# A change to a kernel

A Trainium2 kernel in raw Bass. Each change is traced through the code before it is run; then its result is given, and at the end why.

## The inputs

From the reference program:

~~~python
kernel_name = 'mk_gps_d2_gnn_r8_18c931'
~~~

The reference program's inputs, by name, type and shape:

~~~text
x: float32 [6250, 256]
src: int32 [100000]
dst: int32 [100000]
edge_weight: float32 [100000]
L0_gnn_W_l: float32 [256, 256]
L0_gnn_b_l: float32 [256]
L0_gnn_W_r: float32 [256, 256]
L0_gnn_b_r: float32 [256]
L0_gnn_att: float32 [8, 32]
L0_gnn_bias: float32 [256]
L0_mix_Wq: float32 [256, 256]
L0_mix_bq: float32 [256]
L0_mix_Wk: float32 [256, 256]
L0_mix_bk: float32 [256]
L0_mix_Wv: float32 [256, 256]
L0_mix_bv: float32 [256]
L0_mix_Wfc: float32 [256, 256]
L0_mix_bfc: float32 [256]
L0_ffn_Wg: float32 [256, 8]
L0_ffn_bg: float32 [8]
L0_ffn_W1: float32 [8, 256, 512]
L0_ffn_b1: float32 [8, 512]
L0_ffn_W2: float32 [8, 512, 256]
L0_ffn_b2: float32 [8, 256]
L1_gnn_W1: float32 [256, 64]
L1_gnn_b1: float32 [64]
L1_gnn_W2: float32 [64, 256]
L1_gnn_b2: float32 [256]
L1_mix_w_qkv: float32 [256, 768]
L1_mix_b_qkv: float32 [768]
L1_mix_kln_g: float32 [32]
L1_mix_kln_b: float32 [32]
L1_mix_vln_g: float32 [32]
L1_mix_vln_b: float32 [32]
L1_mix_w1: float32 [256, 256]
L1_mix_b1: float32 [256]
L1_mix_w2: float32 [256, 256]
L1_mix_b2: float32 [256]
L1_ffn_gate_w: float32 [256, 8]
L1_ffn_gate_b: float32 [8]
L1_ffn_w1: float32 [8, 256, 1024]
L1_ffn_b1: float32 [8, 1024]
L1_ffn_w2: float32 [8, 1024, 256]
L1_ffn_b2: float32 [8, 256]
~~~

## The kernel

This version passes the check below. Parts that the changes do not touch are left out, as marked.

~~~python
from contextlib import ExitStack
import numpy as np
import concourse.bass as bass
from concourse import mybir
ALU = mybir.AluOpType
ACT = mybir.ActivationFunctionType
AX = mybir.AxisListType
F32 = mybir.dt.float32
BF16 = mybir.dt.bfloat16
I32 = mybir.dt.int32
U32 = mybir.dt.uint32
P = 128
N = 6250
D = 256
E = 100000
# ... lines 16 to 18 left out
NB = (N + P - 1) // P
LAST = N - (NB - 1) * P
NP = NB * P
NT = (E + P - 1) // P
EP = NT * P
GS = 8
NG = (NT + NB - 1 + GS - 1) // GS
# ... lines 26 to 31 stand in the diff
CH = P // H
CS = NS // CH
CL = CS * P
# ... lines 35 to 37 left out
MH = 64
NE = 8
F0 = 512
T0 = (2 * N) // P + 1 + NE - 1
T0 += T0 % 2
F1 = 1024
CAP = -(-5 * N // (4 * NE))
# ... lines 45 to 50 stand in the diff
    def did(self, ins):
        ins.then_inc(self.sem, 1)
        self.n += 1
    def sync(self):
        self.eng.wait_ge(self.sem, self.base + self.n)
    def begin(self, per):
        self.first, self.per, self.n = self.base + self.n, per, 0
    def at(self, k):
        self.base, self.n = self.first + k * self.per, 0
    def end(self, steps):
        assert self.n == self.per, (self.n, self.per)
        self.base, self.n = self.first + steps * self.per, 0
def pipeline(eng, count, unroll, *stages):
    stages = [(stage + (count,))[0:3] for stage in stages]
    most = max(lag for lag, _, _ in stages)
    def emit(k):
        for lag, work, n in stages:
            if 0 <= k - lag < n:
                work(k - lag, (k - lag) % unroll, (k - lag) // unroll)
    first = -(-most // unroll) + 1
    last = min(n for _, _, n in stages) // unroll
    if last - first < 2:
        first = last = 0
    for k in range(first * unroll):
        emit(k)
    if last > first:
        with eng.Fori(first, last) as i:
            for j in range(unroll):
                for lag, work, _ in stages:
                    work(i * unroll + (j - lag), (j - lag) % unroll, i + (j - lag) // unroll)
    for k in range(last * unroll, count + most):
        emit(k)
def at_least(k, n):
    return not isinstance(k, int) or k >= n
# ... lines 85 to 90 left out
def edge_steps(nc, m, a):
    with ExitStack() as ctx:
        def sb(name, shape, dt=F32):
            return ctx.enter_context(nc.sbuf_tensor("es_" + name, shape, dt))
        def ps(name):
            return ctx.enter_context(nc.psum_tensor("es_" + name, [P, 512], F32))
        pads = sb("pads", [1, 2, EP - E], I32)
        padw = sb("padw", [1, EP - E])
        ends = sb("ends", [1, 2, NT], I32)
        endb = sb("endb", [1, 2, NT], I32)
        endf = sb("endf", [1, 2, NT])
        zero = sb("zero", [1, NT])
# ... lines 103 to 109 stand in the diff
        cnt = sb("cnt", [P, SJ])
        tsel = sb("tsel", [P, SJ])
        qsel = sb("qsel", [P, SJ])
        breal = sb("breal", [P, SJ])
        boff = sb("boff", [P, SJ])
# ... lines 115 to 120 stand in the diff
        fs = m.big0[:, SPAD:2 * SPAD].rearrange("p (j e) -> p j e", e=P)
        fd = m.big0[:, 2 * SPAD:3 * SPAD].rearrange("p (j e) -> p j e", e=P)
        fl = m.big0[:, 3 * SPAD:4 * SPAD].rearrange("p (j e) -> p j e", e=P)
        bank = [ps(f"bank{i}") for i in range(4)]
        copied, padset = m.sem("es_copied"), m.sem("es_padset")
        padded, endsin, planned = m.sem("es_padded"), m.sem("es_endsin"), m.sem("es_planned")
        spread, spreadback, ioted = m.sem("es_spread"), m.sem("es_spreadback"), m.sem("es_ioted")
        rowsin, stored, floats = m.sem("es_rowsin"), m.sem("es_stored"), m.sem("es_floats")
# ... lines 129 to 134 stand in the diff
        xpad, xin = m.sem("es_xpad"), m.sem("es_xin")
        with nc.Block() as block:
            @block.sync
            def _(sp):
                tiles = a["dst"][0:(NT - 1) * P].rearrange("(t e) -> e t", e=P)
                sp.dma_start(ends[:, 0, 0:NT - 1], tiles[0:1, :], allow_slow_non_contiguous=True).then_inc(endsin, 16)
                sp.dma_start(ends[:, 1, 0:NT - 1], tiles[P - 1:P, :], allow_slow_non_contiguous=True).then_inc(endsin, 16)
                sp.dma_start(ends[:, 0, NT - 1:NT], a["dst"][(NT - 1) * P:(NT - 1) * P + 1].rearrange("(a n) -> a n", a=1)).then_inc(endsin, 16)
                sp.dma_start(m.src_p[0:E].rearrange("(a n) -> a n", a=16), a["src"].rearrange("(a n) -> a n", a=16)).then_inc(copied, 16)
                sp.dma_start(m.dst_p[0:E].rearrange("(a n) -> a n", a=16), a["dst"].rearrange("(a n) -> a n", a=16)).then_inc(copied, 16)
                sp.dma_start(m.w_p[0:E].rearrange("(a n) -> a n", a=16), a["edge_weight"].rearrange("(a n) -> a n", a=16)).then_inc(copied, 16)
                sp.wait_ge(padset, 3)
# ... lines 147 to 159 stand in the diff
                for q in range(4):
                    lo, hi = q * (NB - 1) // 4, (q + 1) * (NB - 1) // 4
                    act.dma_start(x[:, lo:hi, :], a["x"][lo * P:hi * P, :].rearrange("(b p) d -> p b d", p=P)).then_inc(xin, 16)
# ... lines 163 to 165 left out
                for buf in (m.buf0_d, m.buf1_d):
                    rows = buf.shape[0] // P
                    for lo in range(0, rows, ZT):
                        hi = min(rows, lo + ZT)
                        act.dma_start(buf[lo * P:hi * P, :].rearrange("(p b) d -> p (b d)", p=P), zeros[:, 0:(hi - lo) * D]).then_inc(zeroed, 16)
                        n += 16
                act.wait_ge(zeroed, n)
            @block.gpsimd
            def _(pool):
# ... lines 175 to 180 left out
                nc.gpsimd.iota(tio[:, :], [[1, NT]], base=0, channel_multiplier=0,
                               allow_small_or_imprecise_dtypes=True).then_inc(ioted, 1)
                nc.gpsimd.iota(sval[:, :], [[P, SJ]], base=0, channel_multiplier=1,
                               allow_small_or_imprecise_dtypes=True).then_inc(ioted, 1)
                pool.wait_ge(planned, 1)
                pool.wait_ge(copied, 48)
                pool.wait_ge(padded, 48)
                for j in range(SJ):
                    at = bass.IndirectOffsetOnAxis(ap=tidx[:, j:j + 1], axis=0)
                    for rows, table in ((rs, m.src_p), (rd, m.dst_p), (rw, m.w_p)):
                        nc.gpsimd.indirect_dma_start(rows[:, j, :], None, table.rearrange("(t e) -> t e", e=P), at)\
                            .then_inc(rowsin, 16)
            @block.vector
# ... lines 194 to 199 stand in the diff
                nc.vector.memset(pads[:, 1, :], N).then_inc(padset, 1)
                nc.vector.memset(padw[:, :], 1.0).then_inc(padset, 1)
                c.did(nc.vector.memset(zero[:, :], 0.0))
# ... lines 203 to 223 left out
                for j in range(SJ):
                    c.did(nc.vector.tensor_scalar(junk[:, :], bc[:, 0, :], sval[:, j:j + 1], None, ALU.is_le, ALU.add,
                                                  accum_out=cnt[:, j:j + 1]))
                    c.sync()
                c.did(nc.vector.tensor_scalar(tsel[:, :], cnt[:, :], -1.0, None, ALU.add))
                c.sync()
                nc.vector.tensor_copy(tidx[:, :], tsel[:, :]).then_inc(planned, 1)
                for j in range(SJ):
                    c.did(nc.vector.scalar_tensor_tensor(junk[:, :], tio[:, :], tsel[:, j:j + 1], bc[:, 1, :],
                                                         ALU.is_equal, ALU.mult, accum_out=qsel[:, j:j + 1]))
                    c.sync()
                c.did(nc.vector.tensor_tensor(breal[:, :], qsel[:, :], sval[:, :], ALU.add))
                c.sync()
                c.did(nc.vector.tensor_scalar(boff[:, :], breal[:, :], float(P), None, ALU.mult))
# ... lines 238 to 243 stand in the diff
                dve.wait_ge(rowsin, 16 * 3 * SJ)
                nc.vector.tensor_copy(fd[:, :, :], rd[:, :, :]).then_inc(floats, 1)
                nc.vector.tensor_copy(fs[:, :, :], rs[:, :, :]).then_inc(floats, 1)
                dve.wait_ge(floats, 1)
# ... lines 248 to 257 stand in the diff
                for i in range(4):
                    last = nc.tensor.matmul(bank[i][:, 0:ndst], ones[:, :], row[:, i // 2, (i % 2) * ndst:(i % 2 + 1) * ndst],
# ... lines 260 to 268 stand in the diff
                        last = nc.tensor.transpose(bank[q % 4][:, i * P:(i + 1) * P], rows[:, 4 * (q % 2) + i, :], m.ident[:, :])
# ... lines 270 to 275 stand in the diff
    if which == 1:
        act.wait_ge(s_var, 1)
        nc.scalar.activation(m.tmp1[:, :], m.tmp0[:, :], ACT.Sqrt).then_inc(s_std, 1)
# ... lines 279 to 292 left out
def project_nodes(nc, m, a):
    with ExitStack() as ctx:
        def sb(name, shape, dt=F32):
            return ctx.enter_context(nc.sbuf_tensor("pn_" + name, shape, dt))
# ... lines 297 to 311 left out
        bank = [ctx.enter_context(nc.psum_tensor(f"pn_bank{i}", [P, 512], F32)) for i in range(8)]
# ... lines 313 to 316 left out
        s = {n: m.sem("pn_" + n) for n in names}
        xt_stored, xl_stored = [s["xtst0"], s["xtst1"]], [s["xlst0"], s["xlst1"]]
        with nc.Block() as block:
            @block.sync
            def _(sp):
# ... lines 322 to 326 left out
                for out, w in ((bcol[:, 0, :], "L0_gnn_b_l"), (bcol[:, 1, :], "L0_gnn_b_r")):
                    sp.dma_start(out, a[w].rearrange("(c p) -> p c", p=P), allow_slow_non_contiguous=True).then_inc(s["weights"], 16)
                sp.dma_start(attc[:, :], a["L0_gnn_att"].rearrange("h c -> (h c)").rearrange("(c p) -> p c", p=P), allow_slow_non_contiguous=True).then_inc(s["weights"], 16)
# ... lines 330 to 405 left out
            def _(pe):
# ... lines 407 to 424 left out
                def project(k, u, r):
# ... lines 426 to 433 left out
                def gram(k, u, r):
                    rows = LAST if isinstance(k, int) and k == NB - 1 else P
# ... lines 436 to 442 left out
def score_edges(nc, m, a):
    with ExitStack() as ctx:
        def sb(name, shape, dt=F32):
            return ctx.enter_context(nc.sbuf_tensor("se_" + name, shape, dt))
# ... lines 447 to 449 left out
        HS = GS // 2
        idx = sb("idx", [P, 4, HS], U32)
        xj = sb("xj", [P, 2, GS, LW])
        half_of = lambda u: xj[:, u // 2, (u % 2) * HS:(u % 2 + 1) * HS, :]
        oh, identb = sb("oh", [P, 2, GS, P], BF16), sb("identb", [P, P], BF16)
# ... lines 455 to 463 left out
        landed, stored = [s[f"xj{u}"] for u in range(4)], [s[f"st{u}"] for u in range(4)]
        key = m.big1[:, 0:CL]
        table = m.xl_d.rearrange("b p d -> (b p) d")
        with nc.Block() as block:
            @block.gpsimd
            def _(pool):
                def gather(h, u, r):
                    if at_least(h, 4):
                        pool.wait_ge(landed[u], 16 * HS * r)
                        pool.wait_ge(s["z_ready"], 2 * h - 6)
                        pool.wait_ge(stored[u], 16 * r)
                    nc.gpsimd.tensor_copy(idx[:, u, :], m.src[:, bass.ds(h * HS, HS)]).then_inc(s["indexed"], 1)
                    pool.wait_ge(s["indexed"], h + 1)
                    pool.sem_inc(s["issued"], 1)
                    for k in range(HS):
                        nc.gpsimd.indirect_dma_start(half_of(u)[:, k, :], None, table,
                                                     bass.IndirectOffsetOnAxis(ap=idx[:, u, k:k + 1], axis=0)).then_inc(landed[u], 16)
# ... lines 481 to 589 left out
def normalise_edges(nc, m, a):
    with ExitStack() as ctx:
        def sb(name, shape, dt=F32):
            return ctx.enter_context(nc.sbuf_tensor("ne_" + name, shape, dt))
# ... lines 594 to 596 left out
        rows = sb("rows", [1, 6, P])
        bank = [ctx.enter_context(nc.psum_tensor(f"ne_bank{i}", [P, 512], F32)) for i in range(4)]
# ... lines 599 to 672 left out
                    V.tensor_copy(v if forward else v[:, :, ::-1], hc(rows[:, 1, :])).then_inc(s["rows"], 1)
# ... lines 674 to 716 left out
def aggregate_edges(nc, m, a):
    with ExitStack() as ctx:
        def sb(name, shape, dt=F32):
            return ctx.enter_context(nc.sbuf_tensor("ae_" + name, shape, dt))
        v = sb("v", [P, 3, GS, AW])
        oh = sb("oh", [P, 2, GS, P])
        bank = [ctx.enter_context(nc.psum_tensor(f"ae_bank{i}", [P, 512], F32)) for i in range(8)]
# ... lines 724 to 727 left out
        landed = [s["in0"], s["in1"], s["in2"]]
# ... lines 729 to 735 left out
        with nc.Block() as block:
# ... lines 737 to 783 left out
                        V.tensor_tensor(to, to, bank[k][:, 0:AW], ALU.add).then_inc(s["added"], 1)
# ... lines 785 to 788 left out
            def _(pe):
                def total(g, w, r):
                    pe.wait_ge(s["oh_ready"], g + 1)
                    pe.wait_ge(s["ex_ready"], g + 1)
                    pe.wait_ge(s["low_ready"], g + 1)
                    for k in range(GS):
                        if k == LOW:
                            pe.wait_ge(s["high_ready"], g + 1)
                        if at_least(g, 1):
                            pe.wait_ge(s["added"], GS * (g - 1) + k + 1)
                        nc.tensor.matmul(bank[k][:, 0:AW], oh[:, w % 2, k, :], v[:, w % 3, k, :], start=True, stop=True)\
                            .then_inc(s["summed"], 1)
# ... lines 801 to 803 left out
def of_block(t, k):
    return t[:, bass.ds(k, 1), :].rearrange("p a d -> p (a d)")
# ... lines 806 to 824 left out
def finish_attention(nc, m, a):
    with ExitStack() as ctx:
        def sb(name, shape, dt=F32):
            return ctx.enter_context(nc.sbuf_tensor("fa_" + name, shape, dt))
# ... lines 829 to 839 left out
        bank = [ctx.enter_context(nc.psum_tensor(f"fa_bank{i}", [P, 512], F32)) for i in range(6)]
        s = {n: m.sem("fa_" + n) for n in ("weights masked sums_made sums_back a_made a_back kv_made t1_made t1_back m0_made m0_back x0 x1 x2 x3 xt0 xt1 xt2 xt3 xb_ready mixed "
                                           "ga_ready gb_ready res_ready sqrt_in sqrt chain stat").split()}
        x_in, xt_in = [s[f"x{u}"] for u in range(4)], [s[f"xt{u}"] for u in range(4)]
        with nc.Block() as block:
            @block.sync
            def _(sp):
# ... lines 847 to 850 left out
                sp.dma_start(bq[:, :], a["L0_mix_bq"].rearrange("(c p) -> p c", p=P), allow_slow_non_contiguous=True).then_inc(s["weights"], 16)
                sp.dma_start(bias[:, :], a["L0_gnn_bias"].partition_broadcast(P)).then_inc(s["weights"], 16)
                sp.dma_start(bfc[:, :], a["L0_mix_bfc"].partition_broadcast(P)).then_inc(s["weights"], 16)
                def load(k, u, r):
# ... lines 855 to 861 left out
                    sp.dma_start(xt[:, u, :], block_rows(m.xnt_d, k)).then_inc(xt_in[u], 16)
# ... lines 863 to 882 left out
            def _(dve):
# ... lines 884 to 934 left out
                def stats(k, u, r):
                    dve.wait_ge(s["res_ready"], k + 1)
                    V.bn_stats(of_block(m.st, k), m.acc[:, bass.ds(k, 1), 0:D].rearrange("p a d -> p (a d)")).then_inc(s["stat"], 1)
# ... lines 938 to 943 left out
            def _(pe):
# ... lines 945 to 976 left out
                def mix(k, u, r):
                    pe.wait_ge(xt_in[u], 16 * (r + 1))
# ... lines 979 to 985 left out
def top_one(V, c, m, score, mask, best, cand):
# ... lines 987 to 989 left out
    c.did(V.tensor_tensor(cand, score, best[:, :].unsqueeze(2).to_broadcast([P, NB, NE]), ALU.is_equal))
    c.sync()
    c.did(V.tensor_tensor(cand, cand, e8, ALU.mult))
    c.sync()
    c.did(V.tensor_reduce(m.tmp1[:, :], cand, AX.X, ALU.min))
# ... lines 995 to 997 left out
def route(nc, m, a, layer):
    with ExitStack() as ctx:
        def sb(name, shape, dt=F32):
            return ctx.enter_context(nc.sbuf_tensor(f"r{layer}_" + name, shape, dt))
        wg, bg = sb("wg", [P, KC, NE]), sb("bg", [P, NE])
# ... lines 1003 to 1010 stand in the diff
        sf = sb("sf", [P, 2, NB])
        disp = sb("disp", [P, 2, 7, D])
        didx = sb("didx", [P, 2, 2, 7], U32)
        bank = [ctx.enter_context(nc.psum_tensor(f"r{layer}_bank{i}", [P, 512], F32)) for i in range(8)]
        s = {n: m.sem(f"r{layer}_" + n) for n in ("weights masks var std xn_ready xt_made xt_ready g_made g_back counted "
                                                  "totals chain l_in exped slots d_ready indexed issued sent0 sent1 experts").split()}
# ... lines 1017 to 1022 left out
        with nc.Block() as block:
# ... lines 1024 to 1029 left out
            def _(pool):
                nc.gpsimd.memset(tri[:, :], 1.0).then_inc(s["masks"], 1)
                nc.gpsimd.memset(valid[:, :], 1.0).then_inc(s["masks"], 1)
                nc.gpsimd.memset(notfirst[:, :, :], 1.0).then_inc(s["masks"], 1)
# ... lines 1034 to 1043 left out
                def dispatch(g, u, r):
                    if at_least(g, 2):
                        pool.wait_ge(sent[u], 16 * 7 * pairs * r)
                    for e in range(pairs):
                        nc.gpsimd.tensor_copy(didx[:, u, e, :], m.slots[:, e, bass.ds(g * 7, 7)]).then_inc(s["indexed"], 1)
                    pool.wait_ge(s["d_ready"], 7 * g + 7)
                    pool.sem_inc(s["issued"], 1)
                    pool.wait_ge(s["indexed"], pairs * (g + 1))
                    pool.sem_inc(s["issued"], 1)
# ... lines 1053 to 1061 left out
            def _(dve):
# ... lines 1063 to 1071 left out
                def gate(k, u, r):
                    dve.wait_ge(s["g_made"], k + 1)
                    V.tensor_tensor(of_block(score, k), bank[4 + u % 2][:, 0:NE], bg[:, :], ALU.add).then_inc(s["g_back"], 1)
# ... lines 1075 to 1214 left out
def experts0(nc, m, a):
    with ExitStack() as ctx:
        def sb(name, shape, dt=F32):
            return ctx.enter_context(nc.sbuf_tensor("e0_" + name, shape, dt))
# ... lines 1219 to 1223 left out
        bank = [ctx.enter_context(nc.psum_tensor(f"e0_bank{i}", [P, 512], F32)) for i in range(8)]
# ... lines 1225 to 1228 left out
        with nc.Block() as block:
# ... lines 1230 to 1282 left out
            def _(pe):
# ... lines 1284 to 1291 left out
                def up(j, u, r):
# ... lines 1293 to 1310 left out
                def down(j, u, r):
# ... lines 1312 to 1322 left out
def combine_and_project(nc, m, a):
    with ExitStack() as ctx:
        def sb(name, shape, dt=F32):
            return ctx.enter_context(nc.sbuf_tensor("cp_" + name, shape, dt))
        G = 7
        NGR = NB // G
        idx = sb("idx", [P, 2, 2, G], U32)
# ... lines 1330 to 1332 left out
        bank = [ctx.enter_context(nc.psum_tensor(f"cp_bank{i}", [P, 512], F32)) for i in range(6)]
        s = {n: m.sem("cp_" + n) for n in ("indexed issued y0 y1 used stat chain weights var std xn_ready xt_made xt_ready "
# ... lines 1335 to 1338 left out
        with nc.Block() as block:
            @block.gpsimd
            def _(pool):
                def gather(g, u, r):
                    if at_least(g, 2):
                        pool.wait_ge(y_in[u], 16 * G * 2 * r)
                        pool.wait_ge(s["used"], g - 1)
                    for e in range(2):
                        nc.gpsimd.tensor_copy(idx[:, u, e, :], m.back[:, e, bass.ds(g * G, G)]).then_inc(s["indexed"], 1)
                    pool.wait_ge(s["indexed"], 2 * (g + 1))
                    pool.sem_inc(s["issued"], 1)
                    for i in range(G):
                        for e in range(2):
                            nc.gpsimd.indirect_dma_start(y[:, u, e, i, :], None, m.y0_d,
                                                         bass.IndirectOffsetOnAxis(ap=idx[:, u, e, i:i + 1], axis=0))\
                                .then_inc(y_in[u], 16)
                pipeline(pool, NGR, 2, (0, gather))
            @block.sync
            def _(sp):
                sp.dma_start(w1[:, :, :], a["L1_gnn_W1"].rearrange("(c p) n -> p c n", p=P)).then_inc(s["weights"], 16)
                def store(g, u, r):
# ... lines 1360 to 1362 left out
                    sp.dma_start(m.t_d[bass.ds(g * G, G)].rearrange("b p n -> p b n"), m.table[:, bass.ds(g * G, G), :])\
                        .then_inc(s["stored"], 16)
                pipeline(sp, NGR, 2, (0, store))
                sp.wait_ge(s["xt_stored"], 16 * NGR)
                sp.wait_ge(s["stored"], 16 * NGR)
# ... lines 1368 to 1427 left out
            def _(pe):
# ... lines 1429 to 1436 left out
                def project(g, i):
# ... lines 1438 to 1443 left out
                    for q in range(KC):
                        last = nc.tensor.matmul(bank[4 + i % 2][:, 0:MH], xt[:, i, q * P:(q + 1) * P], w1[:, q, :],
                                                start=(q == 0), stop=(q == KC - 1))
                    last.then_inc(s["h_made"], 1)
                def work(g, u, r):
                    for i in range(G + 2):
                        if i < G:
                            turn(g, i)
                        if i >= 2:
                            project(g, i - 2)
                pe.wait_ge(s["weights"], 16)
                pipeline(pe, NGR, 2, (0, work))
def convolve(nc, m, a, which):
    with ExitStack() as ctx:
# ... lines 1458 to 1468 stand in the diff
            wkv, bkv = sb("wkv", [P, KC, 2, H, HC]), sb("bkv", [P, 2, H, HC])
            wmean, bmean = sb("wmean", [P, KC, 2, H]), sb("bmean", [P, 2, H])
            kvb, sq = sb("kvb", [P, 2, H, HC]), sb("sq", [P, 2, H, HC])
            var, std, rstd = sb("var", [P, 2, H]), sb("std", [P, 2, H]), sb("rstd", [P, 2, H])
            kn, vn = sb("kn", [P, KC, P + 1]), sb("vn", [P, D])
            s.update({n: m.sem("v0_" + n) for n in ("chain centred kv_made kvb_ready squared summed16 var_ready std_ready rstd_ready "
                                                    "kn_ready kv_used").split()})
            mixed = s["kv_made"]
        else:
            w2, b2 = sb("w2", [P, KC, D]), sb("b2", [P, D])
            ht, xb = sb("ht", [P, KC, P]), sb("xb", [P, D])
            s.update({n: m.sem("v1_" + n) for n in "ht_made ht_ready out_made xn_ready xb_ready mixed res_ready".split()})
            mixed = s["ht_made"]
# ... lines 1482 to 1501 stand in the diff
                    w = a["L1_mix_w_qkv"].rearrange("(c p) (h t d) -> c t p h d", p=P, h=H, t=3)
                    b = a["L1_mix_b_qkv"].rearrange("(h t d) -> t h d", h=H, t=3)
                    for t in range(2):
# ... lines 1505 to 1510 left out
                def load(k, u, r):
                    if at_least(k, 1):
                        sp.wait_ge(mixed, k)
                    sp.dma_start(xt[:, :], block_rows(m.xnt_d, k)).then_inc(s["xt_in"], 16)
                pipeline(sp, NB, 1, (0, load))
            @block.vector
            def _(dve):
                V = nc.vector
                V.memset(m.agg[:, :, :], 0.0).then_inc(s["zeroed"], 1)
                dve.wait_ge(s["zeroed"], 1)
# ... lines 1521 to 1531 left out
                def one_hot(g, u):
                    if at_least(g, 2):
                        dve.wait_ge(s["summed"], g - 1)
                    V.tensor_tensor(oh[:, u, :, :], m.iota[:, :].unsqueeze(1).to_broadcast([P, GS, P]),
                                    m.dl[:, bass.ds(g * GS, GS)].unsqueeze(2).to_broadcast([P, GS, P]),
                                    ALU.is_equal).then_inc(s["oh_ready"], 1)
                def add(g, u):
                    dve.wait_ge(s["summed"], g + 1)
                    blocks = blocks_of(nc, m, mybir.EngineType.DVE, g * GS, GS)
                    for k in range(GS):
                        t = g * GS + k
                        if at_least(t, 1):
                            dve.wait_ge(s["added"], t)
                        V.tensor_tensor(of_block(m.agg, blocks[k]), of_block(m.agg, blocks[k]), bank[u][:, k * MH:(k + 1) * MH],
                                        ALU.add).then_inc(s["added"], 1)
# ... lines 1547 to 1595 left out
            def _(act):
# ... lines 1597 to 1613 left out
                if which == 0:
                    pipeline(act, NB, 1, (1, root), (0, square))
                else:
# ... lines 1617 to 1629 stand in the diff
                    pe.wait_ge(s["xt_in"], 16 * (k + 1))
                    if at_least(k, 1):
                        pe.wait_ge(s["kvb_ready"], k)
# ... lines 1633 to 1636 left out
                def sum_kv(k, u, r):
                    rows_ = LAST if isinstance(k, int) and k == NB - 1 else P
                    first, final = isinstance(k, int) and k == 0, isinstance(k, int) and k == NB - 1
# ... lines 1640 to 1646 left out
                def up(k, u, r):
                    pe.wait_ge(s["xt_in"], 16 * (k + 1))
# ... lines 1649 to 1655 left out
                def down(k, u, r):
                    pe.wait_ge(s["ht_ready"], k + 1)
                    if at_least(k, 1):
                        pe.wait_ge(s["mixed"], k)
                    for q in range(KC):
                        last = nc.tensor.matmul(bank[3][:, 0:D], ht[:, q, :], w2[:, q, :], start=(q == 0), stop=(q == KC - 1))
                    last.then_inc(s["out_made"], 1)
# ... lines 1663 to 1672 stand in the diff
    with ExitStack() as ctx:
        def sb(name, shape, dt=F32):
            return ctx.enter_context(nc.sbuf_tensor("fm_" + name, shape, dt))
        b1row = sb("b1row", [P, MH])
# ... lines 1677 to 1681 left out
        s = {n: m.sem("fm_" + n) for n in "weights chain table stored kvt t_made t_back m_made".split()}
# ... lines 1683 to 1685 left out
        with nc.Block() as block:
            @block.sync
            def _(sp):
# ... lines 1689 to 1694 left out
                for h in range(P // HC):
                    o = slice(h * HC, (h + 1) * HC)
                    for out, v in ((vg, "L1_mix_vln_g"), (vb, "L1_mix_vln_b")):
                        sp.dma_start(out[o, :], a[v].rearrange("(p c) -> p c", c=1), allow_slow_non_contiguous=True).then_inc(s["weights"], 16)
                sp.dma_start(b1[:, :], a["L1_mix_b1"].rearrange("(c p) -> p c", p=P), allow_slow_non_contiguous=True).then_inc(s["weights"], 16)
                for h in range(H):
                    p0 = h * HC % P
                    sp.dma_start(bq[p0:p0 + HC, h * HC // P:h * HC // P + 1],
                                 a["L1_mix_b_qkv"][3 * h * HC:(3 * h + 1) * HC].rearrange("(p c) -> p c", c=1),
                                 allow_slow_non_contiguous=True).then_inc(s["weights"], 16)
                sp.wait_ge(s["table"], 1)
                sp.dma_start(m.t_d.rearrange("b p n -> p b n"), m.table[:, :, :]).then_inc(s["stored"], 16)
                sp.wait_ge(s["stored"], 16)
            @block.vector
            def _(dve):
# ... lines 1710 to 1733 left out
                V.scalar_tensor_tensor(m.table[:, :, :], m.agg[:, :, :], 0.0, dinv, ALU.max, ALU.mult).then_inc(s["table"], 1)
# ... lines 1735 to 1758 left out
def finish_convolution(nc, m, a):
    with ExitStack() as ctx:
        def sb(name, shape, dt=F32):
            return ctx.enter_context(nc.sbuf_tensor("fc_" + name, shape, dt))
        w2, ut, us = sb("w2", [MH + 1, D]), sb("ut", [MH + 1, 4, P]), sb("us", [P, 4, MH])
        bank = [ctx.enter_context(nc.psum_tensor(f"fc_bank{i}", [P, 512], F32)) for i in range(6)]
        s = {n: m.sem("fc_" + n) for n in "weights chain ones u_ready ut_made ut_ready made res_ready stat".split()}
        with nc.Block() as block:
            @block.sync
            def _(sp):
                sp.dma_start(w2[0:MH, :], a["L1_gnn_W2"]).then_inc(s["weights"], 16)
                sp.dma_start(w2[MH:MH + 1, :], a["L1_gnn_b2"].rearrange("(a n) -> a n", a=1)).then_inc(s["weights"], 16)
            @block.vector
            def _(dve):
                V, c = nc.vector, Chain(dve, s["chain"])
                V.memset(ut[MH:MH + 1, :, :], 1.0).then_inc(s["ones"], 1)
                c.did(V.tensor_tensor(m.agg[:, :, :], m.agg[:, :, :], m.table[:, :, :], ALU.add))
                c.sync()
                def scale(k, u, r):
                    if at_least(k, 4):
                        dve.wait_ge(s["ut_made"], k - 3)
                    V.tensor_scalar(us[:, u, :], of_block(m.agg, k), m.dinv[:, bass.ds(k, 1)], None, ALU.mult).then_inc(s["u_ready"], 1)
# ... lines 1781 to 1784 left out
                def stats(k, u, r):
                    dve.wait_ge(s["res_ready"], k + 1)
                    V.bn_stats(of_block(m.st, k), of_block(m.acc, k)[:, 0:D]).then_inc(s["stat"], 1)
                pipeline(dve, NB, 4, (0, scale), (5, finish), (6, stats))
            @block.scalar
            def _(act):
                def evacuate(k, u, r):
# ... lines 1792 to 1794 left out
                    nc.scalar.copy(ut[0:MH, u, :], bank[u][0:MH, 0:P]).then_inc(s["ut_ready"], 1)
                pipeline(act, NB, 4, (0, evacuate))
            @block.tensor
            def _(pe):
                def turn(k, u, r):
# ... lines 1800 to 1802 left out
                    nc.tensor.matmul(bank[u][0:MH, 0:P], us[:, u, :], m.ident[:, :], start=True, stop=True).then_inc(s["ut_made"], 1)
                def project(k, u, r):
# ... lines 1805 to 1819 left out
def experts1(nc, m, a):
    with ExitStack() as ctx:
        def sb(name, shape, dt=F32):
            return ctx.enter_context(nc.sbuf_tensor("e1_" + name, shape, dt))
# ... lines 1824 to 1832 left out
        bank = [ctx.enter_context(nc.psum_tensor(f"e1_bank{i}", [P, 512], F32)) for i in range(8)]
# ... lines 1834 to 1836 left out
        with nc.Block() as block:
            @block.sync
            def _(sp):
# ... lines 1840 to 1843 left out
                def load(j, v, r):
# ... lines 1845 to 1847 left out
                    if v % 2 == 0 and at_least(j, 4):
                        u, e = v // 2, 2 * r + v // 2
                        sp.wait_ge(s["down"], j - 2)
# ... lines 1851 to 1857 left out
            def _(dve):
# ... lines 1859 to 1869 left out
                def finish(j, v, r):
# ... lines 1871 to 1873 left out
                    for t in range(UT):
                        dve.wait_ge(s["y_made"], UT * j + t + 1)
                        V.tensor_tensor(y[:, t, :], y_ps[(UT * v + t) % 2][:, 0:D], of_block(b2, e), ALU.add).then_inc(s["y_ready"], 1)
# ... lines 1877 to 1879 left out
            def _(act):
                def relu(j, v, r):
                    if at_least(j, 1):
                        act.wait_ge(s["down"], j)
# ... lines 1884 to 1890 left out
            def _(pe):
# ... lines 1892 to 1899 left out
                def up(j, v, r):
# ... lines 1901 to 1911 left out
                def down(j, v, r):
# ... lines 1913 to 1921 left out
                    nc.tensor.transpose(xt_ps[0][0:1, 0:P], m.ident[:, 0:1], m.ident[:, :]).then_inc(s["down"], 1)
                pipeline(pe, NU, 4, (1, up), (0, turn), (1, down))
def combine_experts1(nc, m, a):
    with ExitStack() as ctx:
        def sb(name, shape, dt=F32):
            return ctx.enter_context(nc.sbuf_tensor("c1_" + name, shape, dt))
        G = 7
        NGR = NB // G
        idx = sb("idx", [P, 2, G], U32)
        y = sb("y", [P, 2, G, D])
        consts, bad = sb("consts", [P, 3]), sb("bad", [P, 3, G, D], mybir.dt.uint8)
        s = {n: m.sem("c1_" + n) for n in "indexed issued y0 y1 used chain out0 out1".split()}
        y_in, out_done = [s["y0"], s["y1"]], [s["out0"], s["out1"]]
        with nc.Block() as block:
            @block.gpsimd
            def _(pool):
                def gather(g, u, r):
                    if at_least(g, 2):
                        pool.wait_ge(y_in[u], 16 * G * r)
                        pool.wait_ge(s["used"], g - 1)
                        pool.wait_ge(out_done[u], 16 * r)
                    nc.gpsimd.tensor_copy(idx[:, u, :], m.back[:, 0, bass.ds(g * G, G)]).then_inc(s["indexed"], 1)
                    pool.wait_ge(s["indexed"], g + 1)
                    pool.sem_inc(s["issued"], 1)
                    for i in range(G):
                        nc.gpsimd.indirect_dma_start(y[:, u, i, :], None, m.y1_d,
                                                     bass.IndirectOffsetOnAxis(ap=idx[:, u, i:i + 1], axis=0)).then_inc(y_in[u], 16)
                pipeline(pool, NGR, 2, (0, gather))
            @block.vector
            def _(dve):
# ... lines 1952 to 1957 left out
                def combine(g, u, r):
# ... lines 1959 to 1966 left out
                    for i in range(3):
                        c.sync()
                        dve.sem_inc(s["issued"], 1)
# ... lines 1970 to 1987 left out
def memory(nc, ctx):
    m = Chip()
    def sb(name, shape, dt=F32):
        return ctx.enter_context(nc.sbuf_tensor(name, shape, dt))
    def dram(name, shape, dt=F32):
        return nc.dram_tensor(name, shape, dt).ap()
    m.live = []
    def sem(name):
        m.live.append(nc.alloc_semaphore(name=name))
        return m.live[-1]
    m.sem = sem
    m.src_p, m.dst_p, m.w_p = dram("src_p", [EP], I32), dram("dst_p", [EP], I32), dram("w_p", [EP])
# ... lines 2000 to 2008 stand in the diff
    m.slots, m.back, m.etab = sb("slots", [P, 2, NB], U32), sb("back", [P, 2, NB], U32), sb("etab", [1, T0], I32)
    m.xj_d = dram("xj_d", [2 * NG, P, GS // 2 * LW])
    m.ex = sb("ex", [P, NS * H])
# ... lines 2012 to 2017 left out
    m.notfirst = gram[:, 0:NE * NB].rearrange("p (e b) -> p e b", e=NE)
    m.t_d = dram("t_d", [NB, P, MH])
    m.m2, m.c2 = sb("m2", [P, KC, D]), sb("c2", [P, KC])
    m.big0, m.big1 = sb("big0", [P, 2 * CL]), sb("big1", [P, 2 * CL + 8])
    m.table = m.big0[:, 0:NB * MH].rearrange("p (b n) -> p b n", n=MH)
# ... lines 2023 to 2041 left out
        for which in range(2):
# ... lines 2043 to 2069 left out
~~~

## The check

Each version is built for the chip and then run in the instruction-level simulator with its race detector on. The run must end, and the outputs must be finite and agree with the reference within bounds. A version can fail by a data race, a semaphore race, a deadlock, NaN or inf, wrong values, a read of memory that it has not written, or a refusal by the build. The simulator fills memory that was never written with NaN and refuses most reads of bytes that still belong to an earlier tile.

## Change 1, to the kernel above

~~~diff
--- before.py
+++ after.py
@@ -26,6 +26,9 @@
 NG += NG % 2
 NS = NG * GS
 SJ = (NS + P - 1) // P
+TJ = (NT + P - 1) // P
+TG = (NT + GS - 1) // GS
+RING = 96
 SPAD = SJ * P
 LW = D + H
 AW = D + H + 2
@@ -45,6 +48,7 @@
 CT = (CAP + P - 1) // P
 FMAX = 3.4028234e38
 assert NS % CH == 0 and LAST < P and NB % 7 == 0
+assert RING % GS == 0 and 2 * NB * NE <= NS and 2 * NB * MH + RING * MH <= 2 * CL and TG == 2 * NB and NG > TG
 class Chain:
     def __init__(self, eng, sem):
         self.eng, self.sem, self.base, self.n, self.first = eng, sem, 0, 0, 0
@@ -103,7 +107,7 @@
         inc = sb("inc", [1, NT])
         row = sb("row", [1, 2, NT])
         ones = sb("ones", [1, P])
-        bc = sb("bc", [P, 2, NT])
+        bc = m.big0[:, 5 * SPAD:5 * SPAD + 2 * NT].rearrange("p (a t) -> p a t", a=2)
         tio = m.ex[:, 0:NT]
         junk = m.ex[:, NT:2 * NT]
         sval = sb("sval", [P, SJ])
@@ -115,6 +119,9 @@
         bcl = sb("bcl", [P, SJ])
         bint = sb("bint", [P, SJ], I32)
         tidx = sb("tidx", [P, SJ], U32)
+        ssel, sint = sb("ssel", [P, SJ]), sb("sint", [P, SJ], I32)
+        ts = sb("ts", [P, TJ, P], I32)
+        tsf = m.big0[:, 4 * SPAD:4 * SPAD + TJ * P].rearrange("p (j e) -> p j e", e=P)
         rs = sb("rs", [P, SJ, P], I32)
         rd = sb("rd", [P, SJ, P], I32)
         rw = m.big0[:, 0:SPAD].rearrange("p (j e) -> p j e", e=P)
@@ -129,6 +136,7 @@
         turned, turnedback, chain = m.sem("es_turned"), m.sem("es_turnedback"), m.sem("es_chain")
         identset = m.sem("es_identset")
         zeroset, zeroed = m.sem("es_zeroset"), m.sem("es_zeroed")
+        tilesin, tilesf = m.sem("es_tilesin"), m.sem("es_tilesf")
         ndst, ZT = NT // 2, 16
         zeros = m.ex[:, 2 * NT:2 * NT + ZT * D]
         x = m.big1[:, 0:NB * D].rearrange("p (b d) -> p b d", d=D)
@@ -147,13 +155,20 @@
                 sp.dma_start(m.src_p[E:EP].rearrange("(a n) -> a n", a=1), pads[:, 0, :]).then_inc(padded, 16)
                 sp.dma_start(m.dst_p[E:EP].rearrange("(a n) -> a n", a=1), pads[:, 1, :]).then_inc(padded, 16)
                 sp.dma_start(m.w_p[E:EP].rearrange("(a n) -> a n", a=1), padw[:, :]).then_inc(padded, 16)
+                sp.wait_ge(copied, 48)
+                sp.wait_ge(padded, 48)
+                sp.dma_start(ts[:, 0:TJ - 1, :], m.src_p[0:(TJ - 1) * P * P].rearrange("(j p e) -> p j e", p=P, e=P)).then_inc(tilesin, 16)
+                sp.dma_start(ts[0:NT - (TJ - 1) * P, TJ - 1, :], m.src_p[(TJ - 1) * P * P:EP].rearrange("(p e) -> p e", e=P)).then_inc(tilesin, 16)
                 sp.wait_ge(planned, 2)
                 sp.dma_start(m.btab_d.rearrange("(j p) -> p j", p=P), bint[:, :], allow_slow_non_contiguous=True).then_inc(stored, 16)
                 sp.wait_ge(floats, 1)
                 sp.dma_start(m.key_d.rearrange("(j p) e -> p j e", p=P), fd[:, :, :]).then_inc(stored, 16)
-                sp.wait_ge(stored, 32)
-                sp.dma_start(m.btab[:, :], m.btab_d.rearrange("(a n) -> a n", a=1)).then_inc(stored, 16)
+                sp.wait_ge(planned, 3)
+                sp.dma_start(m.stab_d.rearrange("(j p) -> p j", p=P), sint[:, :], allow_slow_non_contiguous=True).then_inc(stored, 16)
                 sp.wait_ge(stored, 48)
+                sp.dma_start(m.btab, m.btab_d[0:NS].rearrange("(a n) -> a n", a=1)).then_inc(stored, 16)
+                sp.dma_start(m.stab, m.stab_d[0:NS].rearrange("(a n) -> a n", a=1)).then_inc(stored, 16)
+                sp.wait_ge(stored, 80)
             @block.scalar
             def _(act):
                 act.wait_ge(xpad, 1)
@@ -194,6 +209,7 @@
             def _(dve):
                 c = Chain(dve, chain)
                 nc.vector.memset(zeros, 0.0).then_inc(zeroset, 1)
+                nc.vector.memset(tsf[:, TJ - 1, :], 0.0).then_inc(tilesf, 1)
                 nc.vector.memset(x[:, NB - 1, :], 0.0).then_inc(xpad, 1)
                 c.did(nc.vector.memset(ends[:, 1, NT - 1:NT], N))
                 nc.vector.memset(pads[:, 0, :], 0).then_inc(padset, 1)
@@ -238,6 +254,18 @@
                 c.did(nc.vector.tensor_scalar(bcl[:, :], breal[:, :], float(NB - 1), None, ALU.min))
                 c.sync()
                 nc.vector.tensor_copy(bint[:, :], bcl[:, :]).then_inc(planned, 1)
+                c.did(nc.vector.tensor_copy(ssel[:, :], tsel[:, :]))
+                for i in range(1, -(-NT // RING)):
+                    c.sync()
+                    c.did(nc.vector.tensor_scalar(cnt[:, :], tsel[:, :], float(i * RING), float(-RING), ALU.is_ge, ALU.mult))
+                    c.sync()
+                    c.did(nc.vector.tensor_tensor(ssel[:, :], ssel[:, :], cnt[:, :], ALU.add))
+                c.sync()
+                nc.vector.tensor_copy(sint[:, :], ssel[:, :]).then_inc(planned, 1)
+                dve.wait_ge(tilesin, 32)
+                dve.wait_ge(tilesf, 1)
+                nc.vector.tensor_copy(tsf[:, 0:TJ - 1, :], ts[:, 0:TJ - 1, :]).then_inc(tilesf, 1)
+                nc.vector.tensor_copy(tsf[0:NT - (TJ - 1) * P, TJ - 1, :], ts[0:NT - (TJ - 1) * P, TJ - 1, :]).then_inc(tilesf, 1)
                 dve.wait_ge(xin, 16 * 5)
                 for b in range(NB):
                     nc.vector.bn_stats(m.st[:, b, :], x[:, b, :])
@@ -248,10 +276,11 @@
                 for j in range(SJ):
                     ins = nc.vector.tensor_scalar(fl[:, j, :], fd[:, j, :], boff[:, j:j + 1], None, ALU.subtract)
                 ins.then_inc(floats, 1)
-                for q, (out, w) in enumerate(((m.src, 4), (m.src, 3), (m.dl, 4), (m.dl, 3), (m.w, 4), (m.w, 3))):
+                for q, (out, w) in enumerate(((m.src, 4), (m.src, 3), (m.dl, 4), (m.dl, 3), (m.w, 4), (m.w, 3), (m.srct, 4), (m.srct, 3))):
                     dve.wait_ge(turned, q + 1)
                     o = 4 * P * (q % 2)
-                    nc.vector.tensor_copy(out[:, o:o + w * P], bank[q % 4][:, 0:w * P]).then_inc(turnedback, 1)
+                    w = min(w * P, (NT if q >= 6 else NS) - o)
+                    nc.vector.tensor_copy(out[:, o:o + w], bank[q % 4][:, 0:w]).then_inc(turnedback, 1)
             @block.tensor
             def _(pe):
                 pe.wait_ge(spread, 1)
@@ -260,9 +289,10 @@
                                             start=True, stop=True)
                 last.then_inc(spreadback, 1)
                 pe.wait_ge(floats, 3)
+                pe.wait_ge(tilesf, 3)
                 pe.wait_ge(ioted, 4)
-                for q in range(6):
-                    rows = (fs, fl, rw)[q // 2]
+                for q in range(8):
+                    rows = (fs, fl, rw, tsf)[q // 2]
                     if q >= 4:
                         pe.wait_ge(turnedback, q - 3)
                     for i in range(4 if q % 2 == 0 else SJ - 4):
@@ -270,6 +300,8 @@
                     last.then_inc(turned, 1)
 def blocks_of(nc, m, engine, step, n):
     return nc.values_load_multi_w_load_instructions(m.btab[0:1, bass.ds(step, n)], engines=(engine,), min_val=0, max_val=NB - 1)[1]
+def slots_of(nc, m, engine, step, n):
+    return nc.values_load_multi_w_load_instructions(m.stab[0:1, bass.ds(step, n)], engines=(engine,), min_val=0, max_val=RING - 1)[1]
 def experts_of(nc, m, engine, tile, n):
     return nc.values_load_multi_w_load_instructions(m.etab[0:1, bass.ds(tile, n)], engines=(engine,), min_val=0, max_val=NE - 1)[1]
 def finish_stats(dve, act, which, nc, m, st, c, s_var, s_std):
@@ -1003,8 +1035,9 @@
         xn, xt = sb("xn", [P, 4, D]), sb("xt", [P, 4, D])
         score = sb("score", [P, NB, NE])
         mask1, mask2, both = sb("mask1", [P, NB, NE]), sb("mask2", [P, NB, NE]), sb("both", [P, NB, NE])
-        cand, tot, incl = sb("cand", [P, NB, NE]), sb("tot", [P, NE, NB]), sb("incl", [P, NE, NB])
-        slot, notfirst = sb("slot", [P, NB, NE]), m.notfirst
+        tot, incl, notfirst = sb("tot", [P, NE, NB]), sb("incl", [P, NE, NB]), m.notfirst
+        cand = m.w[:, 0:NB * NE].rearrange("p (b e) -> p b e", e=NE)
+        slot = m.w[:, NB * NE:2 * NB * NE].rearrange("p (b e) -> p b e", e=NE)
         valid, best, tri = sb("valid", [P, NB]), sb("best", [P, NB]), sb("tri", [P, P])
         base, tiles, tint = sb("base", [P, NE]), sb("tiles", [P, NE]), sb("tint", [P, NE], I32)
         trow = sb("trow", [1, T0])
@@ -1458,11 +1491,11 @@
         def sb(name, shape, dt=F32):
             return ctx.enter_context(nc.sbuf_tensor(f"v{which}_" + name, shape, dt))
         NR = NG // 2
-        idx, rows = sb("idx", [P, 4, GS], U32), sb("rows", [P, 2, GS, MH])
+        rows = m.big0[:, 2 * NB * MH:2 * NB * MH + RING * MH].rearrange("p (r n) -> p r n", n=MH)
         oh = sb("oh", [P, 2, GS, P])
         xt = sb("xt", [P, D])
         bank = [ctx.enter_context(nc.psum_tensor(f"v{which}_bank{i}", [P, 512], F32)) for i in range(8)]
-        s = {n: m.sem(f"v{which}_" + n) for n in "indexed issued in0 in1 oh_ready summed added zeroed xt_in weights".split()}
+        s = {n: m.sem(f"v{which}_" + n) for n in "in0 in1 oh_ready summed added zeroed xt_in weights".split()}
         landed = [s["in0"], s["in1"]]
         table = m.t_d.rearrange("b p n -> (b p) n")
         if which == 0:
@@ -1482,20 +1515,14 @@
         with nc.Block() as block:
             @block.gpsimd
             def _(pool):
-                def copy_indices(g, w, r):
-                    if at_least(g, 4):
-                        pool.wait_ge(landed[w % 2], 16 * GS * (2 * r + w // 2 - 1))
-                    nc.gpsimd.tensor_copy(idx[:, w, :], m.src[:, bass.ds(g * GS, GS)]).then_inc(s["indexed"], 1)
-                def gather(g, w, r):
-                    u = w % 2
-                    if at_least(g, 2):
-                        pool.wait_ge(s["summed"], g - 1)
-                    pool.wait_ge(s["indexed"], g + 1)
-                    pool.sem_inc(s["issued"], 1)
-                    for k in range(GS):
-                        nc.gpsimd.indirect_dma_start(rows[:, u, k, :], None, table,
-                                                     bass.IndirectOffsetOnAxis(ap=idx[:, w, k:k + 1], axis=0)).then_inc(landed[u], 16)
-                pipeline(pool, NG, 4, (0, copy_indices), (1, gather))
+                for g in range(TG):
+                    if g >= 2:
+                        pool.wait_ge(landed[g % 2], 16 * GS * (g // 2))
+                    if g + NB // GS + 2 > RING // GS:
+                        pool.wait_ge(s["summed"], g + NB // GS + 2 - RING // GS)
+                    for t in range(g * GS, min((g + 1) * GS, NT)):
+                        nc.gpsimd.indirect_dma_start(rows[:, t % RING, :], None, table,
+                                                     bass.IndirectOffsetOnAxis(ap=m.srct[:, t:t + 1], axis=0)).then_inc(landed[g % 2], 16)
             @block.sync
             def _(sp):
                 if which == 0:
@@ -1617,13 +1644,20 @@
                     pipeline(act, NB, 1, (0, gelu))
             @block.tensor
             def _(pe):
+                def arrived(k, u, r):
+                    pe.wait_ge(landed[0], 16 * GS * (k + 1))
+                def arrived_odd(k, u, r):
+                    if isinstance(k, int) and k == NB - 1:
+                        pe.wait_ge(landed[1], 16 * (GS * k + NT - (TG - 1) * GS))
+                    else:
+                        pe.wait_ge(landed[1], 16 * GS * (k + 1))
                 def total(g, u):
                     pe.wait_ge(s["oh_ready"], g + 1)
-                    pe.wait_ge(landed[u], 16 * GS * ((g - u) // 2 + 1))
                     if at_least(g, 2):
                         pe.wait_ge(s["added"], GS * (g - 1))
+                    at = slots_of(nc, m, mybir.EngineType.PE, g * GS, GS)
                     for k in range(GS):
-                        last = nc.tensor.matmul(bank[u][:, k * MH:(k + 1) * MH], oh[:, u, k, :], rows[:, u, k, :],
+                        last = nc.tensor.matmul(bank[u][:, k * MH:(k + 1) * MH], oh[:, u, k, :], of_block(rows, at[k]),
                                                 start=True, stop=True)
                     last.then_inc(s["summed"], 1)
                 def project(k, u, r):
@@ -1663,10 +1697,10 @@
                 even, odd = (0, lambda k, u, r: total(2 * k, 0)), (0, lambda k, u, r: total(2 * k + 1, 1))
                 if which == 0:
                     pe.wait_ge(s["centred"], 1)
-                    pipeline(pe, NR, 1, even, (2, sum_kv, NB), (0, project, NB), odd)
+                    pipeline(pe, NR, 1, (0, arrived, NB), even, (2, sum_kv, NB), (0, project, NB), (0, arrived_odd, NB), odd)
                 else:
                     pe.wait_ge(s["weights"], 32)
-                    pipeline(pe, NR, 1, even, (1, down, NB), (0, up, NB), odd)
+                    pipeline(pe, NR, 1, (0, arrived, NB), even, (1, down, NB), (0, up, NB), (0, arrived_odd, NB), odd)
         if which == 0:
             fold_mixer(nc, m, a, bank)
 def fold_mixer(nc, m, a, bank):
@@ -2000,9 +2034,12 @@
     m.btab_d, m.key_d = dram("btab_d", [SPAD], I32), dram("key_d", [SPAD, P])
     m.xnt_d, m.xl_d = dram("xnt_d", [NB, P, D]), dram("xl_d", [NB, P, LW])
     m.ident, m.iota, m.ones = sb("ident", [P, P]), sb("iota", [P, P]), sb("ones", [P, P])
-    m.btab = sb("btab", [1, SPAD], I32)
-    m.src, m.dl = sb("src_steps", [P, SPAD], U32), sb("dl_steps", [P, SPAD])
-    m.w = sb("w_steps", [P, SPAD])
+    tabs = sb("tabs", [2, NS], I32)
+    m.btab, m.stab = tabs[0:1, :], tabs[1:2, :]
+    m.src, m.dl = sb("src_steps", [P, NS], U32), sb("dl_steps", [P, NS])
+    m.w = sb("w_steps", [P, NS])
+    m.srct = sb("src_tiles", [P, NT], U32)
+    m.stab_d = dram("stab_d", [SPAD], I32)
     m.buf0_d, m.y0_d = dram("buf0_d", [T0 * P, D]), dram("y0_d", [T0 * P, D])
     m.buf1_d, m.y1_d = dram("buf1_d", [NE * CT * P, D]), dram("y1_d", [NE * CT * P, D])
     m.dinv, m.prob, m.st, m.e8 = sb("dinv", [P, NB]), sb("prob", [P, NB]), sb("st", [P, NB, 6]), sb("e8", [P, NE])
~~~

### Trace

1. The diff, hunk by hunk.
- Constants `TJ`, `TG`, `RING` and one assert.
- `bc` moves into `m.big0` at `5 * SPAD`. New `ssel`, `sint`, `ts`; `tsf` sits in `m.big0` at `4 * SPAD`. New semaphores `tilesin`, `tilesf`.
- Sync queue: two loads of `ts`, a store to `stab_d`, loads of `m.btab` and `m.stab`; `stored` now ends at 80.
- Vector: a memset of `tsf`, the chain forming `ssel`, copies into `tsf`, and two more evacuations into `m.srct`.
- Tensor: eight transpose groups instead of six, over four banks.
- `slots_of` reads `m.stab`.
- `route`: `cand` and `slot` lie in `m.w`.
- `convolve`: `rows` becomes a ring of 96 tiles in `m.big0`. The gather goes by tile, index copies and `indexed`/`issued` go away, and PE gets stages `arrived` and `arrived_odd`.
- `memory`: `tabs`, narrower `src`, `dl`, `w`; new `srct`, `stab_d`.

2. Constants. N = 6250 gives NB = 49. E = 100000 gives NT = 782 and EP = 100096. NG = 837 // 8 = 104, NS = 832, SJ = 7, SPAD = 896. TJ = 909 // 128 = 7 and TG = 789 // 8 = 98 = 2 * 49. `x` needs 49 * 256 = 12544 columns of `big1`, which fits H = 8: CH = 16, CS = 52, CL = 6656, 2 * CL = 13312. The assert needs 6272 + 6144 = 12416 columns, and 784 <= 832. All its terms hold.

3. `big0` in `edge_steps`. `rw`, `fs`, `fd`, `fl` take columns 0 to 3584, `tsf` 3584 to 4480, `bc` 4480 to 6044. No overlap, and all lie below 13312.

4. `ts` loads. Sync waits `copied` 48 and `padded` 48, so `src_p` has landed. The first load covers 6 * 16384 = 98304 words; the second covers 1792 = 14 * 128 words onto 14 partitions. Vector waits `tilesin` 32, the full count of both. Could sync block vector? The `ts` loads are issued before `sp.wait_ge(planned, 2)`, so no cycle arises.

5. `tsf`. The memset raises `tilesf` to 1 and vector waits for that before overwriting partitions 0 to 13 of slot 6. The copies make it 3, and PE waits for 3. Partitions 14 to 127 of slot 6 hold zeros, so the transpose reads no unwritten bytes.

6. `ssel`. The loop runs i = 1 to 8, each time subtracting 96 where `tsel >= 96 * i`. Tile 781 gives 781 - 768 = 13. Each write of `cnt` and each update of `ssel` has a `c.sync()` between. The result lies in 0 to 95.

7. Tables. The stores raise `stored` to 48, and the loads then wait for 48, which is all three stores complete. The loads raise it to 80 before the block ends. `stab` starts on partition 1 and is read only by register loads; the Trainium skill does not state a limit for that, and no printed builder line refuses it.

8. Transposes. q = 6 uses bank 2 after `turnedback` 3, so q = 2 has been copied; q = 7 uses bank 3 after 4. The widths for `srct` are 512 and min(384, 270) = 270, total 782. For the narrowed step tables they are 512 and 320, total 832. These are right.

9. `m.w` in `route`. The convolution's printed `one_hot` and `total` use `dl`, `oh` and `rows`, not `m.w`. Other uses may sit in left-out lines; nothing printed reads the weights after the first `route`.

10. Ring reuse in `convolve`. Tile group g overwrites group g - 12. The last tile of that group is 8g - 89, and its last step is at most 48 later, 8g - 41, in step group g - 6. Pool waits `summed` >= g + 8 - 12 = g - 4, meaning step groups up to g - 5 are done. This is safe, with one group to spare. The first such wait is g = 5, for 1.

11. Gather counts. Group g adds 8 * 16 = 128 to `landed[g % 2]`. Pool waits for 128 * (g // 2) before reusing a semaphore, so one group is in flight on each. This agrees with the Trainium skill on DMA, which asks for one semaphore per in-flight slot. The last group, g = 97, covers tiles 776 to 781: `range(g * GS, min((g + 1) * GS, NT))` has only 6 tiles. So `landed[1]` ends at 16 * (8 * 48 + 6) = 16 * 390 = 6240, while `landed[0]` ends at 128 * 49 = 6272.

12. PE's first trips. k = 0: `arrived` waits `landed[0]` >= 128, `total(0)` reads tiles up to 7, `arrived_odd` waits `landed[1]` >= 128, `total(1)` reads tiles up to 15. A step never needs a tile above its own index, so each wait is sufficient. A middle trip, k = 20, waits for 2688 on both, met by groups 40 and 41. Pool at g = 41 needs `summed` 37, which PE has supplied by then. No cycle there.

13. PE's last trip of the arrival stages. Does k = 48 reach `arrived_odd` as a Python integer? The special count depends on `isinstance(k, int) and k == NB - 1`. In `pipeline`, `last = min(n for _, _, n in stages) // unroll` is 49 // 1 = 49. For `which == 0` the greatest lag is 2, so `first` is 3; `last - first` is 46, and the dynamic loop stays.

14. The loop is `with eng.Fori(first, last) as i`, and the unrolled tail begins at `range(last * unroll, count + most)`, k = 49. So the loop must cover 3 to 48. Inside it, `work(i * unroll + (j - lag), ...)` gives a lag-0 stage the loop value `i`, not an integer. The emitted branch is therefore `pe.wait_ge(landed[1], 16 * GS * (k + 1))`, and at i = 48 it asks for 128 * 49 = 6272. The integer branch is never emitted: in the tail, `emit(49)` tests `0 <= k - lag < n` with n = 49 and skips the stage.

15. Can `landed[1]` still reach 6272? The only printed increments on it are the gathers, ending at 6240. It is short by 32, the two absent tiles. PE stops at this wait for ever, `total(97)` never runs, and vector's `add` waits on `summed`. Correcting any thought that the existing idiom covers this: `sum_kv` has the same test at lag 2, and its k = 48 falls at pipeline step 50, in the integer tail. The new stage has lag 0. With `which == 1`, `first` is 2 and the same loop covers 48.

16. Remaining places. `landed[0]` at i = 48 asks for 6272 and gets it. Persistent growth is small (`srct` adds 3128 bytes, the narrower tables give back about 1 KiB), while `bc` and the old `rows` leave SBUF; the total cannot be formed.

17. Weighing. Ring reuse, table loads and evacuations close. The shortfall of 32 on `landed[1]` is independent of schedule and is met in the first `convolve`. The forecast is a hang in the PE stream at the last odd arrival wait.

Verdict before the run: it deadlocks (chance of passing: 4 in 100).

### Result

The version deadlocked.

~~~text
DeadlockException: Deadlock detected!
simulate(): machine quiescent with 5 timeline(s) still parked — deadlock:
  The program has branches, so an instruction said to be still to come may never run.
  Core 0: PE is stuck at I-17117 (RegisterAlu, just before kernel.py:304): v0_in1 (Sem101) is 6240 and must be >= 6272. Everything found on this core that adds to it has run; PL I-13962 (DMACopy, kernel.py:1524) is the last in program order.
  Core 0: PL is stuck at I-18181 (EventSemaphore, just after kernel.py:1524): barrier_Pool_Activation_PE_DVE_SP_gather (Sem96) is 1 and must be >= 4. PE I-18174 (Drain, just before kernel.py:1781) would add 1, but comes 251 instructions after I-17117, where PE is stuck; 46 more instructions would add to it.
  Core 0: ACT is stuck at I-16018 (EventSemaphore, just before kernel.py:1628): v0_var_ready (Sem114) is 48 and must be >= 49. DVE I-15049 (TensorScalarPtr, kernel.py:1580) would add 1, but comes 35 instructions after I-14900, where DVE is stuck.
  Core 0: SP is stuck at I-18179 (EventSemaphore, just before kernel.py:1728): barrier_Pool_Activation_PE_DVE_SP_release (Sem97) is 0 and must be >= 1. PL I-18182 (EventSemaphore) would add 4, but comes 1 instruction after I-18181, where PL is stuck; 11 more instructions would add to it.
  Core 0: DVE is stuck at I-14900 (TensorLoad, kernel.py:302): v0_summed (Sem103) is 97 and must be >= 98. PE I-17097 (Matmult, kernel.py:1660) adds 1 on each pass of its loop, and PE is stuck in that loop at I-17117; 7 more instructions would add to it.
~~~

## Trying a fix

Steps 11, 14 and 15 found this: PE waits for `v0_in1` 6272 while Pool's gathers end at 6240. Full gathers in the last group supply the missing 32; tiles 782 and 783 repeat index column 781, so `arrived_odd` needs one count under either loop form.

~~~diff
--- before.py
+++ after.py
@@ -1521,7 +1521,8 @@
                     if g + NB // GS + 2 > RING // GS:
                         pool.wait_ge(s["summed"], g + NB // GS + 2 - RING // GS)
-                    for t in range(g * GS, min((g + 1) * GS, NT)):
+                    for t in range(g * GS, (g + 1) * GS):
+                        col = min(t, NT - 1)
                         nc.gpsimd.indirect_dma_start(rows[:, t % RING, :], None, table,
-                                                     bass.IndirectOffsetOnAxis(ap=m.srct[:, t:t + 1], axis=0)).then_inc(landed[g % 2], 16)
+                                                     bass.IndirectOffsetOnAxis(ap=m.srct[:, col:col + 1], axis=0)).then_inc(landed[g % 2], 16)
             @block.sync
             def _(sp):
@@ -1648,8 +1649,5 @@
                     pe.wait_ge(landed[0], 16 * GS * (k + 1))
                 def arrived_odd(k, u, r):
-                    if isinstance(k, int) and k == NB - 1:
-                        pe.wait_ge(landed[1], 16 * (GS * k + NT - (TG - 1) * GS))
-                    else:
-                        pe.wait_ge(landed[1], 16 * GS * (k + 1))
+                    pe.wait_ge(landed[1], 16 * GS * (k + 1))
                 def total(g, u):
                     pe.wait_ge(s["oh_ready"], g + 1)
~~~

Both arrival semaphores now end at 128 * 49 = 6272, the count PE asks for. The two extra gathers write ring slots 14 and 15, which held tiles 686 and 687; their last steps lie in step group 91 at most, and Pool waits for `summed` 93 before group 97. Slot 13, with tile 781, is untouched. The remaining risk is a later fault in the second `convolve` or the second `route`, which the first run never reached. Chance of passing: 85 in 100.

The patched version passed the check.

The run confirms that full gathers in the last group end the hang, and that neither `convolve` hid a second fault from the check; the patched version was not run on a chip. The patch cures the fault and keeps the ring, at the price of two redundant gathers per `convolve`. No printed place shows the same slip. Naming the second `route` as not reached rested on left-out lines. No hunk was tested alone.

## Why change 1 failed

With `unroll` 1 and the dynamic loop kept, a stage with lag 0 and as many trips as the shortest stage meets its last trip inside `Fori`, by the bounds in `pipeline`, so a count chosen by an integer test is lost. Before the change every group issued `GS` gathers, padding steps included, so one formula served every trip. A chip would hang too: by the Trainium skill each DMA adds 16, so the count asked for is never reached.

The trace in hindsight. The forecast was right, and by the real cause: steps 11, 13, 14 and 15 decided it. The message bears out both counts and places PE's wait inside the loop; step 15's "`total(97)` never runs" fits it as well.

Step 10 holds on a recount: the code gives NG from NT + NB - 1, so the last step of a tile that the ring overwrites is at most 48 later, and 8g - 41 lies in group g - 6. A clause of step 16 is false as worded: `bc` and `rows` give up their own allocations but do not leave SBUF, since both now lie in `m.big0`; the verdict does not rest on it.

Steps 9 and 16 rested on left-out lines. The failing version exercised the ring reuse of step 10 through the last gather in `v0` and never reached `which == 1`; the patched version ran both and passed.

To carry over. When the last trip of a stage gets its own wait count under `isinstance(k, int)`, check that the stage's lag and length and the unroll make the pipeline emit that trip outside the dynamic loop, or make the trips alike, as by padding a short DMA group, so that one formula serves every trip.
